# A change to a kernel

A Trainium2 kernel in raw Bass. Each change is traced through the code before it is run; then its result is given, and at the end why.

## The inputs

From the reference program:

~~~python
kernel_name = 'mk_adj_resnorm_d1_adj_r2_4e70a7'
_drawn_inputs = setup_inputs
def setup_inputs(seed: int=0):
    np.random.seed(seed)
    _w = jnp.asarray
    def _rec_inputs():
        import jax
        import jax.numpy as jnp
        _gk = jax.random.key(seed)
        x = -9.806e-05 + 1 * jax.random.normal(jax.random.fold_in(_gk, 1), (8192, 128), jnp.float32)
        _a = jax.random.bernoulli(jax.random.fold_in(_gk, 2), 0.00195312, (8192, 8192))
        _a = jnp.logical_or(_a, jnp.eye(8192, dtype=bool))
        _af = _a.astype(jnp.float32)
        _af = _af * jax.random.uniform(jax.random.fold_in(_gk, 3), (8192, 8192), jnp.float32, 0.05, 1)
        adj = _af
        return (x, adj)
    x, adj = _rec_inputs()
    def _L0_gnn_setup():
        import jax, jax.numpy as jnp
        import numpy as np
        def _lap_mul(A, x):
            d = 1.0 / jnp.sqrt(jnp.sum(A, axis=-1))
            return d[:, None] * (A @ (d[:, None] * x))
        key = jax.random.key(seed)
        k1, k2, k3, k4, k5, k6 = jax.random.split(key, 6)
        N, D_IN, D_OUT = (2048, 128, 128)
        x = jax.random.normal(k1, (N, D_IN), dtype=jnp.float32)
        A = jax.random.uniform(k2, (N, N), dtype=jnp.float32)
        s1 = 1.0 / np.sqrt(D_IN)
        W1 = jax.random.uniform(k3, (D_IN, D_OUT), minval=-s1, maxval=s1, dtype=jnp.float32)
        b1 = jax.random.uniform(k4, (D_OUT,), minval=-s1, maxval=s1, dtype=jnp.float32)
        W2 = jax.random.uniform(k5, (D_IN, D_OUT), minval=-s1, maxval=s1, dtype=jnp.float32)
        b2 = jax.random.uniform(k6, (D_OUT,), minval=-s1, maxval=s1, dtype=jnp.float32)
        return {'x': x, 'A': A, 'W1': W1, 'b1': b1, 'W2': W2, 'b2': b2, 'sigma': 1, 'k': 4}
    _L0_gnn_all = _L0_gnn_setup()
    _L0_gnn_in = {k: v for k, v in _L0_gnn_all.items() if k in ('W1', 'b1', 'W2', 'b2')}
    del _L0_gnn_all
    return {'x': x, 'adj': adj, 'L0_gnn_W1': _L0_gnn_in['W1'], 'L0_gnn_b1': _L0_gnn_in['b1'], 'L0_gnn_W2': _L0_gnn_in['W2'], 'L0_gnn_b2': _L0_gnn_in['b2']}
def setup_inputs(seed=0):
    import zlib
    import numpy as np
    out = dict(_drawn_inputs(seed))
    spreads = {}
    factors = {}
    for name, (base, spread) in spreads.items():
        noise = np.random.default_rng([zlib.crc32(name.encode()), seed]).standard_normal(out[name].shape)
        drawn = base * np.exp(spread * noise) if base else spread * noise
        out[name] = jnp.asarray(drawn.astype(out[name].dtype))
    for name, factor in factors.items():
        out[name] = (out[name] * factor).astype(out[name].dtype)
    return out
~~~

## The kernel

This version passes the check below. Parts that the changes do not touch are left out, as marked.

~~~python
from contextlib import ExitStack
import concourse.bass as bass
from concourse import mybir
F32 = mybir.dt.float32
F32R = mybir.dt.float32r
BF16 = mybir.dt.bfloat16
U32 = mybir.dt.uint32
I32 = mybir.dt.int32
ALU = mybir.AluOpType
ACT = mybir.ActivationFunctionType
AX_X = mybir.AxisListType.X
P = 128
BLK = 512
TPB = BLK // P
GT = 8
KNN = 4
TOP = 8
KEEP = 3
BANKS1 = 6
LAG = 2
EPS_D2 = 1e-10
EPS_LN = 1e-5
ds = bass.ds
def gnn_resnorm(nc, x, xT, adjb, W1, b1, W2, b2, out):
    N, D = x.shape
    NT = N // P
    NB = N // BLK
    NG = NT // GT
    BPG = GT // TPB
    IBS = NB // GT
    QW = 2048
    NQ = N // QW
    HW = 2 * BLK
    NH = N // HW
    NC = NQ * TOP
# ... lines 36 to 42 stand in the diff
        return [(r + KEEP + 1 + k) % NB for k in range(NB)]
    kept_slots = [STREAM + sum(e + 1 for e in range(1, d)) for d in range(1, KEEP + 2)]
    SLOTS1 = kept_slots[KEEP]
    def slot1(r, k):
        if k < PER_ROW:
            use, slot = divmod(r * PER_ROW + k, STREAM)
        else:
            d = k - PER_ROW + 1
            use, at = divmod(r, d + 1)
# ... lines 52 to 68 left out
    for r, jb in pass1:
# ... lines 70 to 78 left out
    with whole:
# ... lines 80 to 82 left out
        def sem(name):
            return whole.enter_context(nc.semaphore(name))
        def psum(name, shape):
            return whole.enter_context(nc.psum_tensor(name, shape, F32))
        sb = maker(whole)
        aggT = sb("aggT", [P, N])
        y1 = sb("y1", [P, NT * D])
        w1 = sb("w1", [P, D])
        w2 = sb("w2", [P, D])
        b1b = sb("b1b", [P, D])
        ident = sb("ident", [P, P])
        ones = sb("ones", [P, P])
        half = sb("half", [P, GT * KNN])
        neghalf = sb("neghalf", [P, GT])
        iota_c = sb("iota_c", [P, NC])
        quarter_at = sb("quarter_at", [P, NC])
        rs_all = sb("rs_all", [P, NT])
        d1_all = sb("d1_all", [P, NT])
        d2_all = sb("d2_all", [P, NT])
        sq_all = sb("sq_all", [P, NT])
        s_all = sb("s_all", [P, NT * KNN])
        nb_all = sb("nb_all", [P, NT * KNN], U32)
# ... lines 105 to 114 stand in the diff
        agg_zeroed = sem("agg_zeroed")
        loaded = [sem(f"loaded{k}") for k in range(SLOTS1)]
        rows_added = sem("rows_added")
# ... lines 118 to 126 left out
        p2_rows = sem("p2_rows")
        usum_ready = sem("usum_ready")
        z_ready = sem("z_ready")
        zstep = sem("zstep")
        z_done = sem("z_done")
# ... lines 132 to 139 stand in the diff
        gram_free = sem("gram_free")
        gram_ready = sem("gram_ready")
        quarter_ready = sem("quarter_ready")
        quarter_keyed = sem("quarter_keyed")
        quarter_free = sem("quarter_free")
        knn_step = sem("knn_step")
        grp_step = sem("grp_step")
        v_ready = sem("v_ready")
# ... lines 148 to 153 stand in the diff
        xg_loaded = sem("xg_loaded")
        xtg_loaded = sem("xtg_loaded")
        psx_ready = sem("psx_ready")
        yw_done = sem("yw_done")
        yw_stored = sem("yw_stored")
        a_loaded = [sem(f"a_loaded{k}") for k in range(IBS * BPG)]
        block_used = sem("block_used")
        prod_ready = sem("prod_ready")
        prod_free = sem("prod_free")
# ... lines 163 to 167 left out
        ofin_ready = sem("ofin_ready")
        fin_ready = sem("fin_ready")
        fin_step = sem("fin_step")
# ... lines 171 to 180 left out
        acc = s1("acc", [P, WB])
        scope.close()
        right = ExitStack()
# ... lines 184 to 202 stand in the diff
        xw_g = s3("xw_g", [P, GT * D])
        stat_h = s3("stat_h", [P, 2, P], F32R)
        stat_l = s3("stat_l", [P, 2, P], F32R)
        cand = s3("cand", [P, 2, NC])
        cand_at = s3("cand_at", [P, GT, NC], U32)
        cand_f = cand_at[:].bitcast(F32)
        pick = s3("pick", [P, GT, NC])
        topv = s3("topv", [P, GT, TOP])
        top_at = s3("top_at", [P, GT, TOP], U32)
        top_f = s3("top_f", [P, GT, KNN])
        nb_f = s3("nb_f", [P, GT, KNN])
# ... lines 214 to 220 stand in the diff
        right.close()
        right = ExitStack()
        sr = maker(right)
        gsum = y1
        rows4 = sr("rows4", [P, 2, 4 * KNN, D], F32, "right")
        idx_c = sr("idx_c", [P, 2, 4 * KNN], U32, "right")
        s_c = sr("s_c", [P, 2, 4 * KNN], F32, "right")
        ofin = sr("ofin", [P, 2, IBS, BLK], F32, "right")
        xb = sr("xb", [P, 2, GT, D], F32, "right")
        res = sr("res", [P, GT, D], F32, "right")
# ... lines 231 to 238 left out
        a_tail = sr("a_tail", [P, IBS * BPG, WB], F32, "right")
# ... lines 240 to 242 left out
        def apart(eng):
            eng.sem_inc(wait_carrier, 1)
# ... lines 245 to 249 left out
        def _(sp):
# ... lines 251 to 259 left out
            for r in range(NB):
                for k, jb in enumerate(columns(r)):
# ... lines 262 to 264 left out
                    sp.dma_start(ring1[:, slot, :], adjb[r, jb]).then_inc(loaded[slot], 16)
                    if r == 0 and k == 0:
                        sp.dma_start(y1[:].rearrange("p (t f) -> p t f", f=D), x_t).then_inc(consts_loaded, 16)
            for m, (ib, jb) in enumerate(pass2):
                if m < R2:
                    slot_free(m, uses1(m))
                else:
                    was_ib, was_jb = pass2[m - R2]
                    if was_jb == NB - 1:
                        sp.wait_ge(p2_rows, was_ib + 1)
                    else:
                        sp.wait_ge(p2_blocks, m - R2 + 1 - was_ib)
                sp.dma_start(ring2[:, m % R2, :], adjb[ib, jb]).then_inc(loaded[m % R2], 16)
            def load_a(g, q, ring, slots):
                s = g * GT + q
                for i in range(IBS * BPG):
                    c, b = divmod(i, BPG)
                    if slots[i] == i and len(set(slots)) == 3:
                        if i == 0:
                            sp.wait_ge(prod_ready, s * IBS + IBS)
                    elif slots[i] != i:
                        sp.wait_ge(block_used, s * IBS + 1)
                    elif b == 0:
                        sp.wait_ge(block_used, s * IBS + c - 1)
                    else:
                        sp.wait_ge(prod_ready, s * IBS + c + 1)
                    sp.dma_start(ring[:, slots[i], :], adjb[q * IBS + c, g * BPG + b]).then_inc(a_loaded[i], 16)
            sp.wait_ge(p2_rows, LONE)
# ... lines 293 to 296 left out
            sp.wait_ge(gram_ready, NH * NT)
            sp.wait_ge(quarter_keyed, NQ * NT)
# ... lines 299 to 302 left out
        def _(pool):
            n = [0]
            def made(ins):
                n[0] += 1
                ins.then_inc(pool_consts, 1)
# ... lines 308 to 320 left out
            with pool.Fori(0, NB) as ib:
                pool.wait_ge(rs_ready, ib + 1)
                pool.tensor_tensor(d1_c[:], rs_c[:], neghalf[:, 0:TPB], ALU.pow).then_inc(d1_ready, 1)
            pool.wait_ge(usum_ready, NB)
            pool.memset(aggT[:], 0.0).then_inc(agg_zeroed, 1)
            def add_squares(t):
                for q in range(NQ):
                    pool.wait_ge(quarter_ready, t * NQ + q + 2)
                    pool.tensor_tensor(keys[:, q, :], keys[:, q, :], sqb[:, q * QW:(q + 1) * QW], ALU.add
                                       ).then_inc(quarter_keyed, 1)
            def store_table(g):
# ... lines 332 to 374 stand in the diff
            pool.wait_ge(yw_stored, 16 * NG)
            with pool.Fori(0, (NT // 4) // 2) as half_s:
                s = half_s * 2
                for par in range(2):
                    pool.wait_ge(gsum_done, s + par + 1)
                    pool.tensor_copy(idx_c[:, par, :], nb_all[:, ds((s + par) * (4 * KNN), 4 * KNN)]
# ... lines 381 to 388 left out
        @block.scalar
        def _(act):
            for count in (gram_free, quarter_ready, ycur_ready):
# ... lines 392 to 398 stand in the diff
                act.activation(rs_c[:], ps_rs[:, 0:TPB], ACT.Copy).then_inc(rs_ready, 1)
                act.activation(rs_all[:, ds(ib * TPB, TPB)], ps_rs[:, 0:TPB], ACT.Copy)
                act.wait_ge(d1_ready, ib + 1)
                for k in range(TPB):
                    ys = y1[:, ds(ib * WB // TPB + k * D, D)]
                    act.activation(ys, ys, ACT.Copy, scale=d1_c[:, k:k + 1])
                act.activation(d1_all[:, ds(ib * TPB, TPB)], d1_c[:], ACT.Copy).then_inc(y1_ready, 1)
            with act.Fori(0, KEEP + 1) as ib:
                row1(ib)
            with act.Fori(0, LONE // BANKS1) as six:
                for k in range(BANKS1):
                    saved = six * BANKS1 + k
                    act.wait_ge(p1_rows, saved + 1)
                    act.activation(aggT[:, ds(saved * BLK, BLK)], banks1[k], ACT.Copy).then_inc(agg_saved, 1)
# ... lines 413 to 425 stand in the diff
                ins.then_inc(stat_ready, 1)
            def scores(t, par, last=False):
                for h in range(NH):
                    act.wait_ge(gram_ready, t * NH + h + 1)
                    q = h // 2
                    if h % 2 == 0:
                        act.wait_ge(quarter_free, t * NQ + q + 1)
                    ins = act.activation(keys[:, q, (h % 2) * HW:(h % 2 + 1) * HW],
                                         gb[:, 2 * (h % 2):2 * (h % 2) + 2, :].rearrange("p a b -> p (a b)"),
                                         ACT.Copy)
                    ins.then_inc(gram_free, 1) if h % 2 == 0 else ins.then_inc(quarter_ready, 1)
                    if h == 0 and not last:
                        stationary(t + 1, 1 - par)
            def load_group(g):
                if not isinstance(g, int) or g > 0:
                    act.wait_ge(yw_stored, 16 * g)
                act.dma_start(xw_g[:], xT[:, ds(g * (GT * P), GT * P)]).then_inc(xtg_loaded, 16)
            def load_x(g):
                act.dma_start(ystage[:], x_t[:, ds(g * GT, GT), :]).then_inc(xg_loaded, 16)
            def exp_group(g):
                act.wait_ge(r_ready, g + 1)
                if not isinstance(g, int) or g > 0:
                    act.wait_ge(ystage_ready, g)
                act.activation(s_g[:].rearrange("p a b -> p (a b)"), r_g[:].rearrange("p a b -> p (a b)"),
                               ACT.Exp, scale=-0.5).then_inc(s_ready, 1)
            def next_rows(g, more=True):
                act.wait_ge(ystage_ready, g + 1)
                act.wait_ge(prod_ready, (g * GT + 1) * IBS)
                act.activation(ycur[:], ystage[:].rearrange("p t f -> p (t f)"), ACT.Copy).then_inc(ycur_ready, 1)
                act.wait_ge(ycur_ready, g + 2)
                if more:
                    load_x(g + 1)
            def group(g, product, first=False, last=False):
                if product:
# ... lines 460 to 468 stand in the diff
                with act.Fori(0, pairs // 2) as half_k:
                    k = half_k * 2
                    scores(g * GT + 2 + k, 0)
                    scores(g * GT + 3 + k, 1)
                if last:
# ... lines 474 to 484 stand in the diff
            with act.Fori(LAG, NG - 1) as g:
# ... lines 486 to 493 stand in the diff
            act.wait_ge(gram_ready, NH * NT)
            act.wait_ge(pool_consts, CONSTS + 1)
            def finish(q, par, more):
# ... lines 497 to 499 left out
                act.dma_start(out_t[:, ds(q * GT, GT), :], y_out[:, par]).then_inc(y_stored[par], 16)
# ... lines 501 to 505 left out
            with act.Fori(0, (GT - 2) // 2) as half_q:
                q = half_q * 2
# ... lines 508 to 512 left out
                act.wait_ge(y_stored[par], 16 * (GT // 2 + 1))
        @block.tensor
        def _(pe):
# ... lines 516 to 522 stand in the diff
                    pe.wait_ge(rows_added, (NB - 1) * (r + 1))
                    if r >= 1:
                        pe.wait_ge(y1_ready, r)
                    for it in range(TPB):
                        for jt in range(TPB):
                            mm = pe.matmul(ps_rs[:, it:it + 1], acc[:, jt * BLK + it * P:jt * BLK + (it + 1) * P],
                                           ones[:, 0:1], start=(jt == 0), stop=(jt == TPB - 1))
                    mm.then_inc(rowsum_ready, 1)
                    continue
                slot, use = slot1(r, columns(r).index(jb))
# ... lines 533 to 535 left out
                if jb >= r:
                    pe.wait_ge(y1_ready, jb + 1)
                for jt in range(TPB):
                    mm = pe.matmul(banks1[r % BANKS1], y1[:, (jb * TPB + jt) * D:(jb * TPB + jt + 1) * D],
# ... lines 540 to 542 left out
                mm.then_inc(p1_rows if done1[r, jb][0] else p1_blocks, 1)
            def z_product(r):
# ... lines 545 to 547 left out
                for it in range(TPB):
                    mm = pe.matmul(ps_z[:, it * D:(it + 1) * D], usum[:, it * P:(it + 1) * P], w1[:],
                                   start=True, stop=True)
                mm.then_inc(z_ready, 1)
            def z_transpose(r):
                pe.wait_ge(z_done, r + 1)
                if r >= 1:
                    pe.wait_ge(zl_done, r)
# ... lines 556 to 569 stand in the diff
                if first and ib >= 1:
# ... lines 571 to 577 stand in the diff
                for z_step, v in z_after.get((ib, jb), ()):
# ... lines 579 to 601 stand in the diff
                        pe.matmul(bank, stat_h[:, par, :], zTh[:, cols], start=True, stop=False)
# ... lines 603 to 675 stand in the diff
            dve.sem_inc(yw_done, 1)
            for r in range(NB):
                before, _ = slot1(r, 0)
                for k in range(1, NB):
# ... lines 680 to 687 left out
                    dve.tensor_tensor(acc[:], ring1[:, before, :] if k == 1 else acc[:], ring1[:, slot, :],
                                      ALU.add).then_inc(rows_added, 1)
            dve.wait_ge(p1_rows, NB)
            dve.wait_ge(consts_loaded, 4 * 16)
            def finish_z(v, ib):
                at = 7 * v
                dve.tensor_copy(d1_z[:], d1_all[:, ds(ib * TPB, TPB)]).then_inc(zstep, 1)
# ... lines 695 to 697 left out
                for it in range(TPB):
                    dve.scalar_tensor_tensor(out=z_c[:, it, :], in0=ps_z[:, it * D:(it + 1) * D],
                                             scalar=d1_z[:, it:it + 1], in1=b1b[:], op0=ALU.mult,
                                             op1=ALU.add).then_inc(zstep, 1)
# ... lines 702 to 706 left out
                for it in range(TPB):
                    ins = dve.tensor_tensor_reduce(out=junk[:, it, :], in0=z_c[:, it, :], in1=z_c[:, it, :],
                                                   scale=1.0, scalar=0.0, op0=ALU.mult, op1=ALU.add,
                                                   accum_out=sq_c[:, it:it + 1])
                ins.then_inc(zstep, 1)
                dve.wait_ge(zstep, at + 7)
                dve.tensor_copy(sq_all[:, ds(ib * TPB, TPB)], sq_c[:]).then_inc(z_done, 1)
                dve.wait_ge(zh_done, v + 1)
                cols = ds(ib * BLK, BLK)
                dve.tensor_tensor(zTl[:, cols], ps_zt, zTh[:, cols].bitcast(F32),
                                  ALU.subtract).then_inc(zl_done, 1)
            for ib in range(LONE, NB):
                v = ib - LONE
                dve.wait_ge(z_ready, v + 1)
                dve.tensor_copy(usum[:], banks1[ib % BANKS1]).then_inc(usum_ready, 1)
                finish_z(v, ib)
            dve.wait_ge(agg_saved, LONE)
            with dve.Fori(0, LONE // 2) as half_two:
                for par in range(2):
# ... lines 726 to 747 stand in the diff
                    dve.wait_ge(quarter_keyed, (g * GT + k) * NQ + q + 1)
                    c8 = cand[:, k % 2, q * TOP:(q + 1) * TOP]
                    apart(dve)
# ... lines 751 to 753 left out
                    dve.max_index(cand_at[:, k, q * TOP:(q + 1) * TOP], c8, keys[:, q, :]
                                  ).then_inc(quarter_free, 1)
                dve.max(topv[:, k, :], cand[:, k % 2, :]).then_inc(knn_step, 1)
# ... lines 757 to 767 stand in the diff
                    dve.wait_ge(r_ready, g)
                dve.wait_ge(knn_step, (g * GT + GT) * (NQ + 1))
                sq = sq_all[:, ds(g * GT, GT)].unsqueeze(2).to_broadcast([P, GT, KNN])
                dve.scalar_tensor_tensor(out=v_g[:], in0=topv[:, :, 0:KNN], scalar=-2.0, in1=sq,
                                         op0=ALU.mult, op1=ALU.add).then_inc(grp_step, 1)
                dve.wait_ge(grp_step, at + 1)
                dve.tensor_scalar(v_g[:], v_g[:], 0.0, EPS_D2, ALU.max, ALU.add).then_inc(v_ready, 1)
# ... lines 775 to 777 left out
                dve.tensor_tensor(cand_f, cand_f, quarter_at[:].unsqueeze(1).to_broadcast([P, GT, NC]),
                                  ALU.add).then_inc(grp_step, 1)
                dve.wait_ge(grp_step, at + 4)
                for k in range(KNN):
# ... lines 782 to 787 left out
                    dve.tensor_tensor(pick[:], pick[:], cand_f, ALU.mult).then_inc(grp_step, 1)
                    dve.wait_ge(grp_step, at + 6 + 3 * k)
                    dve.tensor_reduce(nb_f[:, :, k], pick[:], AX_X, ALU.add).then_inc(grp_step, 1)
# ... lines 791 to 820 stand in the diff
                dve.tensor_copy(s_c[:, par, :], s_all[:, ds(s * (4 * KNN), 4 * KNN)]).then_inc(scal_ready, 1)
                dve.wait_ge(scal_ready, s + 1)
                dve.wait_ge(gathered[par], (s - par) * (4 * KNN * 8) + 16 * 4 * KNN)
                for k in range(KNN):
                    if k:
                        dve.wait_ge(gs_step, s * 3 + k)
                    for i in range(4):
                        to = gsum[:, ds(s * (4 * D) + i * D, D)]
                        j = i * KNN + k
                        if k == 0:
                            ins = dve.tensor_scalar(to, rows4[:, par, j, :], s_c[:, par, j:j + 1], None, ALU.mult)
                        else:
                            ins = dve.scalar_tensor_tensor(out=to, in0=rows4[:, par, j, :],
# ... lines 834 to 860 stand in the diff
                dve.wait_ge(gsum_done, 2 * q + 4)
                if not isinstance(q, int) or q > 0:
# ... lines 863 to 869 stand in the diff
                    dve.wait_ge(b2_loaded, 16)
# ... lines 871 to 877 stand in the diff
                                                   in1=xb[:, par, i, :], op0=ALU.mult, op1=ALU.add)
                ins.then_inc(norm_step, 1)
                dve.wait_ge(norm_step, at + 3)
                for i in range(GT):
                    ins = dve.bn_stats(stats[:, i, :], res[:, i, :])
                ins.then_inc(norm_step, 1)
                dve.wait_ge(norm_step, at + 4)
                apart(dve)
                for i in range(GT):
                    ins = dve.bn_aggr(mv[:, i, :], stats[:, i, :])
                ins.then_inc(var_ready, 1)
# ... lines 889 to 892 left out
                for i in range(GT):
                    ins = dve.tensor_scalar(y_out[:, par, i, :], res[:, i, :], mv[:, i, 0:1], rstd[:, i:i + 1],
                                            ALU.subtract, ALU.mult)
                ins.then_inc(y_ready, 1)
# ... lines 897 to 929 left out
~~~

## The check

Each version is built for the chip and then run in the instruction-level simulator with its race detector on. The run must end, and the outputs must be finite and agree with the reference within bounds. A version can fail by a data race, a semaphore race, a deadlock, NaN or inf, wrong values, a read of memory that it has not written, or a refusal by the build. The simulator fills memory that was never written with NaN and refuses most reads of bytes that still belong to an earlier tile.

## Change 1, to the kernel above

~~~diff
--- before.py
+++ after.py
@@ -36,7 +36,7 @@
     STREAM = 7
     PER_ROW = NB - KEEP
     LONE = NB - 1 - KEEP
-    R2 = 6
+    R2 = 4
     WB = TPB * BLK
     assert D == P and IBS == 2 and NB == 16 and NG > LAG + 1 and LONE % BANKS1 == 0
     def columns(r):
@@ -105,10 +105,10 @@
         rs_c = sb("rs_c", [P, TPB])
         d1_c = sb("d1_c", [P, TPB])
         gb = psum("gb", [P, 4, BLK])
-        pp = psum("pp", [P, 2, BLK])
-        px = psum("px", [P, 2, BLK])
+        pp = psum("pp", [P, 2, IBS, BLK])
+        px = pp[:, 1]
         ps_rs, ps_z, ps_zt = (gb[:, k, :] for k in range(3))
-        banks1 = [px[:, 0, :], px[:, 1, :], gb[:, 3, :], pp[:, 1, :], gb[:, 1, :], gb[:, 2, :]]
+        banks1 = [px[:, 0, :], px[:, 1, :], gb[:, 3, :], pp[:, 0, 1, :], gb[:, 1, :], gb[:, 2, :]]
         consts_loaded = sem("consts_loaded")
         pool_consts = sem("pool_consts")
         wait_carrier = sem("wait_carrier")
@@ -132,8 +132,7 @@
         zt_ready = sem("zt_ready")
         zh_done = sem("zh_done")
         zl_done = sem("zl_done")
-        sq_step = sem("sq_step")
-        diag_ready = sem("diag_ready")
+        zsq_ready = sem("zsq_ready")
         sqb_ready = sem("sqb_ready")
         sqb_done = sem("sqb_done")
         stat_ready = sem("stat_ready")
@@ -148,6 +147,7 @@
         r_ready = sem("r_ready")
         s_ready = sem("s_ready")
         pool_step = sem("pool_step")
+        d2_ready = sem("d2_ready")
         ystage_ready = sem("ystage_ready")
         ycur_ready = sem("ycur_ready")
         nb_ready = sem("nb_ready")
@@ -184,19 +184,20 @@
         sr = maker(right)
         zTh = sr("zTh", [P, N], F32R, "right")
         zTl = sr("zTl", [P, N], F32R, "right")
+        sqb = sr("sqb", [P, N], F32, "right")
         scope = ExitStack()
         s2 = maker(scope)
         ring2 = s2("ring2", [P, R2, WB])
         usum = s2("usum", [P, BLK])
         z_c = s2("z_c", [P, TPB, D])
         junk = s2("junk", [P, TPB, D])
+        zsq = s2("zsq", [P, BLK])
         d1_z = s2("d1_z", [P, TPB])
         sq_c = s2("sq_c", [P, TPB])
         scope.close()
         scope = ExitStack()
         s3 = maker(scope)
         keys = y1[:, :].rearrange("p (s w) -> p s w", w=QW)
-        sqb = sr("sqb", [P, N], F32, "right")
         a_ring = s3("a_ring", [P, 3, WB])
         ycur = s3("ycur", [P, GT * D])
         ystage = s3("ystage", [P, GT, D])
@@ -214,7 +215,6 @@
         v_g = s3("v_g", [P, GT, KNN])
         r_g = s3("r_g", [P, GT, KNN])
         s_g = s3("s_g", [P, GT, KNN])
-        sq_c4 = s3("sq_c4", [P, 2, TPB])
         sum_a = s3("sum_a", [P, GT])
         sum_b = s3("sum_b", [P, GT])
         d2_g = s3("d2_g", [P, GT])
@@ -332,43 +332,51 @@
                 pool.wait_ge(yw_done, g + 2)
                 pool.dma_start(yw_t[:, ds(g * GT, GT), :], xw_g[:].rearrange("p (t f) -> p t f", f=D)
                                ).then_inc(yw_stored, 16)
-            def weights(g):
+            def distance_root(g):
                 pool.wait_ge(v_ready, g + 1)
                 pool.tensor_tensor(r_g[:].rearrange("p a b -> p (a b)"), v_g[:].rearrange("p a b -> p (a b)"),
                                    half[:], ALU.pow).then_inc(r_ready, 1)
+            def row_weights(g):
                 pool.wait_ge(s_ready, g + 1)
                 pool.tensor_copy(s_all[:, ds(g * (GT * KNN), GT * KNN)], s_g[:].rearrange("p a b -> p (a b)"))
                 pool.tensor_tensor(sum_a[:], s_g[:, :, 0], s_g[:, :, 1], ALU.add).then_inc(pool_step, 1)
                 pool.tensor_tensor(sum_b[:], s_g[:, :, 2], s_g[:, :, 3], ALU.add).then_inc(pool_step, 1)
-                pool.wait_ge(pool_step, 5 * g + 2)
+                pool.wait_ge(pool_step, 4 * g + 2)
                 pool.tensor_tensor(sum_a[:], sum_a[:], sum_b[:], ALU.add).then_inc(pool_step, 1)
-                pool.wait_ge(pool_step, 5 * g + 3)
+                pool.wait_ge(pool_step, 4 * g + 3)
                 pool.tensor_tensor(sum_b[:], sum_a[:], rs_all[:, ds(g * GT, GT)], ALU.add).then_inc(pool_step, 1)
-                pool.wait_ge(pool_step, 5 * g + 4)
+                pool.wait_ge(pool_step, 4 * g + 4)
                 pool.wait_ge(yw_done, g + 1)
-                pool.tensor_tensor(d2_g[:], sum_b[:], neghalf[:], ALU.pow).then_inc(pool_step, 1)
-                pool.wait_ge(pool_step, 5 * g + 5)
+                pool.tensor_tensor(d2_g[:], sum_b[:], neghalf[:], ALU.pow).then_inc(d2_ready, 1)
+            def scaled_rows(g):
+                pool.wait_ge(d2_ready, g + 1)
                 pool.tensor_copy(d2_all[:, ds(g * GT, GT)], d2_g[:])
                 pool.wait_ge(xg_loaded, 16 * (g + 1))
                 pool.tensor_tensor(ystage[:], ystage[:], d2_g[:].unsqueeze(2).to_broadcast([P, GT, D]),
                                    ALU.mult).then_inc(ystage_ready, 1)
-            def group(g, first=False, second=False):
+            def group(g, first=False):
                 add_squares(g * GT)
                 add_squares(g * GT + 1)
                 if not first:
-                    if not second:
-                        store_table(g - 2)
-                    weights(g - 1)
-                with pool.Fori(2, GT) as k:
+                    distance_root(g - 1)
+                add_squares(g * GT + 2)
+                if not first:
+                    row_weights(g - 1)
+                add_squares(g * GT + 3)
+                if not first:
+                    scaled_rows(g - 1)
+                with pool.Fori(4, GT) as k:
                     add_squares(g * GT + k)
-            pool.wait_ge(sqb_done, NB + 2)
+                if not first:
+                    store_table(g - 1)
+            pool.wait_ge(sqb_done, NB)
             group(0, first=True)
-            group(1, second=True)
-            with pool.Fori(2, NG) as g:
+            with pool.Fori(1, NG) as g:
                 group(g)
-            store_table(NG - 2)
-            weights(NG - 1)
+            distance_root(NG - 1)
+            row_weights(NG - 1)
             store_table(NG - 1)
+            scaled_rows(NG - 1)
             pool.wait_ge(gram_ready, NH * NT)
             pool.memset(eps_c[:], EPS_LN).then_inc(pool_consts, 1)
             pool.wait_ge(nb_ready, NG)
@@ -392,7 +400,6 @@
                 act.sem_inc(count, 1)
             for count in y_stored:
                 act.sem_inc(count, 16)
-            act.sem_inc(sqb_done, 2)
             act.wait_ge(consts_loaded, 4 * 16)
             def row1(ib):
                 act.wait_ge(rowsum_ready, ib + 1)
@@ -413,13 +420,18 @@
                     row1(saved + (KEEP + 1))
             act.wait_ge(rowsum_ready, NB)
             act.wait_ge(p1_rows, NB)
-            def high_part(v, ib):
+            def high_part(v, ib, par):
                 act.wait_ge(zt_ready, v + 2)
+                act.activation(zsq[:], ps_zt, ACT.Square).then_inc(zsq_ready, 1)
                 act.activation(zTh[:, ds(ib * BLK, BLK)], ps_zt, ACT.Copy).then_inc(zh_done, 1)
-            with act.Fori(0, NB - LONE) as v:
-                high_part(v, v + LONE)
-            with act.Fori(0, LONE) as ib:
-                high_part(ib + (NB - LONE), ib)
+                act.wait_ge(sqb_ready, v + 1)
+                act.activation(sqb[:, ds(ib * BLK, BLK)], px[:, par, :], ACT.Copy, scale=-0.5).then_inc(sqb_done, 1)
+            with act.Fori(0, (NB - LONE) // 2) as half_v:
+                for par in range(2):
+                    high_part(half_v * 2 + par, half_v * 2 + (LONE + par), par)
+            with act.Fori(0, LONE // 2) as half_b:
+                for par in range(2):
+                    high_part(half_b * 2 + (NB - LONE + par), half_b * 2 + par, par)
             def stationary(t, par):
                 for dst, src in ((stat_h, zTh), (stat_l, zTl)):
                     ins = act.activation(dst[:, par, :], src[:, ds(t * P, P)].bitcast(F32), ACT.Copy)
@@ -460,9 +472,7 @@
                     next_rows(g - LAG)
                 scores(g * GT, 0)
                 scores(g * GT + 1, 1)
-                if first:
-                    load_x(0)
-                else:
+                if not first:
                     exp_group(g - 1)
                     load_group(g - 1)
                 pairs = GT - 2 if not last else GT - 4
@@ -474,11 +484,8 @@
                     scores(g * GT + GT - 2, 0)
                     scores(g * GT + GT - 1, 1, last=True)
             act.wait_ge(zl_done, NB)
-            with act.Fori(0, NB // 2) as half_b:
-                for par in range(2):
-                    b = half_b * 2 + par
-                    act.wait_ge(sqb_ready, b + 3)
-                    act.activation(sqb[:, ds(b * BLK, BLK)], px[:, par, :], ACT.Copy).then_inc(sqb_done, 1)
+            act.wait_ge(p2_rows, LONE)
+            load_x(0)
             stationary(0, 0)
             group(0, False, first=True)
             group(1, False)
@@ -486,8 +493,8 @@
                 group(g, True)
             group(NG - 1, True, last=True)
             next_rows(NG - 2)
+            load_group(NG - 1)
             exp_group(NG - 1)
-            load_group(NG - 1)
             next_rows(NG - 1, more=False)
             def norm_load(q, par):
                 act.dma_start(xb[:, par], x_t[:, ds(q * GT, GT), :]).then_inc(xb_loaded[par], 16)
@@ -516,7 +523,6 @@
             pe.wait_ge(pool_consts, CONSTS)
             for count in (z_ready, zt_ready):
                 pe.sem_inc(count, 1)
-            pe.sem_inc(sqb_ready, 2)
             begun = set()
             for r, jb in pass1:
                 if jb is None:
@@ -556,14 +562,22 @@
                 for it in range(TPB):
                     mm = pe.transpose(ps_zt[:, it * P:(it + 1) * P], z_c[:, it, :], ident[:])
                 mm.then_inc(zt_ready, 1)
+            def z_squares(r):
+                pe.wait_ge(zsq_ready, r + 1)
+                if r >= 2:
+                    pe.wait_ge(sqb_done, r - 1)
+                mm = pe.matmul(px[:, r % 2, :], ones[:], zsq[:], start=True, stop=True)
+                mm.then_inc(sqb_ready, 1)
             FULL = NB - LONE
             z_after = {}
             for v in range(FULL):
                 z_after.setdefault((0, KEEP + 1 + 3 * v), []).append((z_product, v))
-                z_after.setdefault((0, KEEP + 3 + 3 * v), []).append((z_transpose, v))
+                z_after.setdefault((0, KEEP + 2 + 3 * v), []).append((z_transpose, v))
+                z_after.setdefault((0, KEEP + 3 + 3 * v), []).append((z_squares, v))
             for ib in range(1, LONE):
                 z_after.setdefault((ib, ib + KEEP + 1), []).append((z_product, FULL + ib - 1))
-                z_after.setdefault((ib, min(ib + KEEP + 3, NB - 1)), []).append((z_transpose, FULL + ib - 1))
+                z_after.setdefault((ib, min(ib + KEEP + 2, NB - 1)), []).append((z_transpose, FULL + ib - 1))
+                z_after.setdefault((ib, min(ib + KEEP + 3, NB - 1)), []).append((z_squares, FULL + ib - 1))
             pe.wait_ge(agg_saved, LONE)
             for m, (ib, jb) in enumerate(pass2):
                 first = jb == ib + KEEP + 1
@@ -571,7 +585,7 @@
                     pe.wait_ge(usum_ready, FULL + ib - 1)
                 pe.wait_ge(loaded[m % R2], 16 * (uses1(m % R2) + m // R2 + 1))
                 for jt in range(TPB):
-                    mm = pe.matmul(pp[:, ib % 2, :], y1[:, (jb * TPB + jt) * D:(jb * TPB + jt + 1) * D],
+                    mm = pe.matmul(pp[:, 0, ib % 2, :], y1[:, (jb * TPB + jt) * D:(jb * TPB + jt + 1) * D],
                                    ring2[:, m % R2, jt * BLK:(jt + 1) * BLK],
                                    start=(first and jt == 0), stop=(jb == NB - 1 and jt == TPB - 1))
                 mm.then_inc(p2_rows if jb == NB - 1 else p2_blocks, 1)
@@ -579,23 +593,15 @@
                     z_step(v)
             z_product(NB - 1)
             z_transpose(NB - 1)
-            with pe.Fori(0, NB // 2) as half_b:
-                for par in range(2):
-                    b = half_b * 2 + par
-                    pe.wait_ge(diag_ready, b + 1)
-                    pe.wait_ge(sqb_done, b + 1)
-                    mm = pe.matmul(px[:, par, :], ones[:], ystage[:, par * TPB:(par + 1) * TPB, :].rearrange(
-                        "p a b -> p (a b)"), start=True, stop=True)
-                    mm.then_inc(sqb_ready, 1)
+            z_squares(NB - 1)
             pe.wait_ge(zl_done, NB)
             pe.sem_inc(prod_ready, IBS)
-            def scores(t, par):
-                pe.wait_ge(stat_ready, t + 1)
-                for h in range(NH):
+            def score_quarter(t, par, q):
+                for h in range(2 * q, 2 * q + 2):
                     if h % 2 == 0:
-                        pe.wait_ge(gram_free, t * NQ + h // 2 + 1)
+                        pe.wait_ge(gram_free, t * NQ + q + 1)
                     else:
-                        pe.wait_ge(quarter_ready, t * NQ + h // 2 + 1)
+                        pe.wait_ge(quarter_ready, t * NQ + q + 1)
                     for c in range(2):
                         bank = gb[:, 2 * (h % 2) + c, :]
                         cols = slice((2 * h + c) * BLK, (2 * h + c + 1) * BLK)
@@ -603,73 +609,80 @@
                         pe.matmul(bank, stat_h[:, par, :], zTl[:, cols], start=False, stop=False)
                         mm = pe.matmul(bank, stat_l[:, par, :], zTh[:, cols], start=False, stop=True)
                     mm.then_inc(gram_ready, 1)
-            def product(s, c, tail=False, last=False):
-                if last:
-                    pe.wait_ge(ofin_ready, (s - (NG - 1) * GT - 1) * IBS + c + 1)
-                else:
-                    pe.wait_ge(prod_free, s * IBS + c + 1)
-                for b in range(BPG):
-                    i = c * BPG + b
-                    a = (a_tail if tail else a_ring)[:, i if tail else i % 3, :]
-                    pe.wait_ge(a_loaded[i], (s + 1) * 16)
-                    for jt in range(TPB):
-                        k = b * TPB + jt
-                        mm = pe.matmul(pp[:, c, :], ycur[:, k * D:(k + 1) * D], a[:, jt * BLK:(jt + 1) * BLK],
-                                       start=(k == 0), stop=(k == GT - 1))
-                    mm.then_inc(prod_ready if b == BPG - 1 else block_used, 1)
-            def x_w2(g):
+            def a_block(s, par, i, tail=False, last=False):
+                c, b = divmod(i, BPG)
+                if b == 0:
+                    if last:
+                        pe.wait_ge(ofin_ready, (s - (NG - 1) * GT - 2) * IBS + c + 1)
+                    else:
+                        pe.wait_ge(prod_free, s * IBS + c + 1)
+                a = (a_tail if tail else a_ring)[:, i if tail else i % 3, :]
+                pe.wait_ge(a_loaded[i], (s + 1) * 16)
+                for jt in range(TPB):
+                    k = b * TPB + jt
+                    mm = pe.matmul(pp[:, par, c, :], ycur[:, k * D:(k + 1) * D], a[:, jt * BLK:(jt + 1) * BLK],
+                                   start=(k == 0), stop=(k == GT - 1))
+                mm.then_inc(prod_ready if b == BPG - 1 else block_used, 1)
+            def x_w2(g, banks):
                 pe.wait_ge(xtg_loaded, 16 * (g + 1))
-                pe.wait_ge(yw_done, g + 1)
                 for k in range(GT):
-                    mm = pe.matmul(px[:, k // TPB, (k % TPB) * D:(k % TPB + 1) * D], xw_g[:, k * P:(k + 1) * P],
+                    mm = pe.matmul(banks[:, k // TPB, (k % TPB) * D:(k % TPB + 1) * D], xw_g[:, k * P:(k + 1) * P],
                                    w2[:], start=True, stop=True)
                 mm.then_inc(psx_ready, 1)
+            def tile(g, k, par, product):
+                pe.wait_ge(stat_ready, g * GT + k + 1)
+                for q in range(NQ):
+                    score_quarter(g * GT + k, par, q)
+                    if product:
+                        if q == 0:
+                            pe.wait_ge(ycur_ready, g - LAG + 2)
+                        a_block((g - LAG) * GT + k, par, q)
+            def group(g, product, first=False):
+                with pe.Fori(0, GT // 2 - 1) as half_k:
+                    for par in range(2):
+                        tile(g, half_k * 2 + par, par, product)
+                tile(g, GT - 2, 0, product)
+                if not first:
+                    if product:
+                        pe.wait_ge(prod_free, ((g - LAG) * GT + GT - 2) * IBS + IBS)
+                    x_w2(g - 1, px)
+                    if product:
+                        pe.wait_ge(yw_done, g + 1)
+                tile(g, GT - 1, 1, product)
+            assert IBS * BPG == NQ
+            group(0, False, first=True)
+            group(1, False)
+            with pe.Fori(LAG, NG) as g:
+                group(g, True)
+            pe.wait_ge(quarter_ready, NQ * NT + 1)
+            pe.wait_ge(gram_free, NQ * NT + 1)
+            x_w2(NG - 1, gb[:, 2:4, :])
+            def tail_step(s, par, last=False):
+                for i in range(IBS * BPG):
+                    a_block(s, par, i, tail=True, last=last)
+            pe.wait_ge(ycur_ready, NG - LAG + 2)
             with pe.Fori(0, GT // 2) as half_k:
-                k = half_k * 2
-                scores(k, 0)
-                scores(k + 1, 1)
-            with pe.Fori(0, GT // 2) as half_k:
-                k = half_k * 2
-                scores(k + GT, 0)
-                scores(k + GT + 1, 1)
-            x_w2(0)
-            with pe.Fori(LAG, NG) as g:
-                with pe.Fori(0, GT // 2) as half_k:
-                    k = half_k * 2
-                    for par in range(2):
-                        scores(g * GT + k + par, par)
-                        pe.wait_ge(ycur_ready, g - LAG + 2)
-                        for c in range(IBS):
-                            product((g - LAG) * GT + k + par, c)
-                x_w2(g - 1)
-            pe.wait_ge(ycur_ready, NG - LAG + 2)
-            for c in range(IBS):
-                product((NG - LAG) * GT, c, tail=True)
-            x_w2(NG - 1)
-            with pe.Fori(1, GT) as k:
-                for c in range(IBS):
-                    product((NG - LAG) * GT + k, c, tail=True)
+                for par in range(2):
+                    tail_step(half_k * 2 + ((NG - LAG) * GT + par), par)
             def last_product(q, par):
                 pe.wait_ge(ofin_ready, IBS * (q + 1))
                 pe.wait_ge(fin_step, q + 1)
                 for c in range(IBS):
                     for it in range(TPB):
-                        mm = pe.matmul(px[:, c, it * D:(it + 1) * D], ofin[:, par, c, it * P:(it + 1) * P],
-                                       w2[:], start=True, stop=True)
+                        mm = pe.matmul(gb[:, 2 * par + c, it * D:(it + 1) * D],
+                                       ofin[:, par, c, it * P:(it + 1) * P], w2[:], start=True, stop=True)
                 mm.then_inc(fin_ready, 1)
-            end = (NG - 1) * GT
+            def last_step(q, par, last):
+                for i in range(IBS * BPG):
+                    if i == BPG and (last or par):
+                        last_product(q - 1, 1 - par)
+                    a_block(q + (NG - 1) * GT, par, i, tail=True, last=last)
             pe.wait_ge(ycur_ready, NG + 1)
-            product(end, 0, True)
-            product(end, 1, True)
-            product(end + 1, 0, True, True)
-            last_product(0, 0)
-            product(end + 1, 1, True, True)
+            last_step(0, 0, False)
+            last_step(1, 1, False)
             with pe.Fori(1, GT // 2) as half_q:
-                q = half_q * 2
                 for par in range(2):
-                    product(q + end + par, 0, True, True)
-                    last_product(q + par - 1, 1 - par)
-                    product(q + end + par, 1, True, True)
+                    last_step(half_q * 2 + par, par, True)
             last_product(GT - 1, 1)
         @block.vector
         def _(dve):
@@ -726,22 +739,11 @@
                     ib = half_two * 2 + par
                     dve.wait_ge(p2_rows, ib + 1)
                     dve.wait_ge(z_ready, ib + (NB - LONE + 1))
-                    dve.tensor_tensor(usum[:], pp[:, par, :], aggT[:, ds(ib * BLK, BLK)],
+                    dve.tensor_tensor(usum[:], pp[:, 0, par, :], aggT[:, ds(ib * BLK, BLK)],
                                       ALU.add).then_inc(usum_ready, 1)
                     finish_z(ib + (NB - LONE), ib)
-            dve.wait_ge(p2_rows, LONE)
-            with dve.Fori(0, NB // 2) as half_b:
-                for par in range(2):
-                    b = half_b * 2 + par
-                    dve.wait_ge(sqb_ready, b + 1)
-                    dve.tensor_copy(sq_c4[:, par, :], sq_all[:, ds(b * TPB, TPB)]).then_inc(sq_step, 1)
-                    dve.wait_ge(sq_step, b + 1)
-                    for k in range(TPB):
-                        ins = dve.tensor_scalar(ystage[:, par * TPB + k, :], ident[:], sq_c4[:, par, k:k + 1],
-                                                -0.5, ALU.mult, ALU.mult)
-                    ins.then_inc(diag_ready, 1)
             dve.sem_inc(quarter_free, NQ)
-            dve.sem_inc(prod_free, IBS)
+            dve.sem_inc(prod_free, 2 * IBS)
             def neighbours(g, k):
                 at = (g * GT + k) * (NQ + 1)
                 for q in range(NQ):
@@ -757,11 +759,11 @@
                 dve.wait_ge(knn_step, at + NQ + 1)
                 apart(dve)
                 dve.max_index(top_at[:, k, :], topv[:, k, :], cand[:, k % 2, :])
-            def add_product(s, q, c):
+            def add_product(s, q, c, par):
                 dve.wait_ge(prod_ready, s * IBS + c + 1 + IBS)
                 cols = q * IBS * BLK + c * BLK
                 cols = ds(cols, BLK) if not isinstance(cols, int) else slice(cols, cols + BLK)
-                dve.tensor_tensor(aggT[:, cols], aggT[:, cols], pp[:, c, :], ALU.add).then_inc(prod_free, 1)
+                dve.tensor_tensor(aggT[:, cols], aggT[:, cols], pp[:, par, c, :], ALU.add).then_inc(prod_free, 1)
             def distances(g):
                 at = g * 16
                 if not isinstance(g, int) or g > 0:
@@ -791,30 +793,30 @@
                 dve.wait_ge(grp_step, at + 16)
                 dve.tensor_copy(nb_all[:, ds(g * (GT * KNN), GT * KNN)], nb_f[:].rearrange("p a b -> p (a b)")
                                 ).then_inc(nb_ready, 1)
-            def table_rows(g):
+            def table_rows(g, banks):
                 dve.wait_ge(psx_ready, g + 1)
-                dve.wait_ge(ystage_ready, g + 1)
+                dve.wait_ge(d2_ready, g + 1)
                 for c in range(2):
                     ins = dve.tensor_tensor(
                         xw_g[:, c * BLK:(c + 1) * BLK].rearrange("p (t f) -> p t f", f=D),
-                        px[:, c, :].rearrange("p (t f) -> p t f", f=D),
+                        banks[:, c, :].rearrange("p (t f) -> p t f", f=D),
                         d2_g[:, c * TPB:(c + 1) * TPB].unsqueeze(2).to_broadcast([P, TPB, D]), ALU.mult)
                 ins.then_inc(yw_done, 1)
-            def group(g, product):
+            def group(g, product, first=False):
                 for k in range(GT):
                     neighbours(g, k)
                     if product:
                         for c in range(IBS):
-                            add_product((g - LAG) * GT + k, k, c)
+                            add_product((g - LAG) * GT + k, k, c, k % 2)
+                    if k == GT - 2 and not first:
+                        table_rows(g - 1, px)
                 distances(g)
             dve.wait_ge(pool_consts, CONSTS)
-            group(0, False)
+            group(0, False, first=True)
+            dve.wait_ge(agg_zeroed, 1)
             group(1, False)
-            table_rows(0)
-            dve.wait_ge(agg_zeroed, 1)
             with dve.Fori(LAG, NG) as g:
                 group(g, True)
-                table_rows(g - 1)
             dve.wait_ge(gram_ready, NH * NT)
             dve.sem_inc(gsum_done, 2)
             def sum_neighbours(s, par):
@@ -834,27 +836,21 @@
                                                            scalar=s_c[:, par, j:j + 1], in1=to,
                                                            op0=ALU.mult, op1=ALU.add)
                     ins.then_inc(gsum_done if k == KNN - 1 else gs_step, 1)
-            s0 = (NG - LAG) * GT
-            add_product(s0, 0, 0)
-            add_product(s0, 0, 1)
-            table_rows(NG - 1)
+            def step(q, par):
+                for c in range(IBS):
+                    add_product(q + (NG - LAG) * GT, q, c, par)
+            table_rows(NG - 1, gb[:, 2:4, :])
             dve.wait_ge(yw_done, NG + 1)
-            dve.sem_inc(fin_step, 1)
-            sum_neighbours(0, 0)
-            add_product(s0 + 1, 1, 0)
-            add_product(s0 + 1, 1, 1)
-            sum_neighbours(1, 1)
-            with dve.Fori(1, GT // 2) as half_q:
-                q = half_q * 2
+            dve.sem_inc(fin_step, 2)
+            with dve.Fori(0, GT // 2) as half_q:
                 for par in range(2):
-                    add_product(q + s0 + par, q + par, 0)
-                    add_product(q + s0 + par, q + par, 1)
-                    sum_neighbours(q + par, par)
+                    step(half_q * 2 + par, par)
+                    sum_neighbours(half_q * 2 + par, par)
             def complete(q, par):
                 for c in range(IBS):
                     dve.wait_ge(prod_ready, (q + (NG - 1) * GT) * IBS + c + 1 + IBS)
                     dve.tensor_tensor(ofin[:, par, c, :], aggT[:, ds(q * (IBS * BLK) + c * BLK, BLK)],
-                                      pp[:, c, :], ALU.add).then_inc(ofin_ready, 1)
+                                      pp[:, par, c, :], ALU.add).then_inc(ofin_ready, 1)
             def norm(q, par):
                 at = q * 5
                 dve.wait_ge(fin_ready, q + 1)
@@ -863,7 +859,7 @@
                     dve.wait_ge(y_ready, q)
                 for c in range(IBS):
                     ins = dve.tensor_tensor(res[:, c * TPB:(c + 1) * TPB, :].rearrange("p t f -> p (t f)"),
-                                            px[:, c, :], gsum[:, ds(q * (GT * D) + c * BLK, BLK)], ALU.add)
+                                            gb[:, 2 * par + c, :], gsum[:, ds(q * (GT * D) + c * BLK, BLK)], ALU.add)
                 ins.then_inc(fin_step, 1)
                 dve.tensor_copy(d2_f[:], d2_all[:, ds(q * GT, GT)]).then_inc(norm_step, 1)
                 if isinstance(q, int) and q == 0:
@@ -871,7 +867,7 @@
                 dve.wait_ge(xb_loaded[par], (q - par) * 8 + 16)
                 dve.tensor_tensor(xb[:, par], xb[:, par], b2b[:].unsqueeze(1).to_broadcast([P, GT, D]),
                                   ALU.add).then_inc(norm_step, 1)
-                dve.wait_ge(fin_step, q + 2)
+                dve.wait_ge(fin_step, q + 3)
                 dve.wait_ge(norm_step, at + 2)
                 for i in range(GT):
                     ins = dve.scalar_tensor_tensor(out=res[:, i, :], in0=res[:, i, :], scalar=d2_f[:, i:i + 1],
~~~

### Trace

1. Hunks in order.
 - R2 goes 6 to 4.
 - `pp` becomes [P,2,2,512] and `px` is `pp[:, 1]`; `banks1[3]` is `pp[:,0,1]`.
 - New semaphores `zsq_ready` and `d2_ready`; `sq_step` and `diag_ready` are gone.
 - `sqb` is allocated in phase 2, `zsq` is added to s2, and `sq_c4` is dropped.
 - Pool splits `weights` into `distance_root`, `row_weights` and `scaled_rows`, and stores tables one group sooner.
 - ACT `high_part` also makes squares and `sqb`; `load_x(0)` and `load_group(NG-1)` move.
 - PE gains `z_squares`, products interleaved per quarter on `pp[:,par]`, a moved `x_w2`, and a tail using `gb`.
 - DVE: `prod_free` pre-increment 4, `table_rows` at k=6, `fin_step` pre-increment 2, and `norm` reads `gb`.

2. PSUM: gb 4 banks plus pp 2·2·2048 B = 4 banks makes 8. Every `banks1` entry is one whole bank, and the six are distinct (px0, px1, gb3, pp01, gb1, gb2).

3. SBUF. s2: 32768 + 4·2048 + 32 = 40992 B, plus right 3·32768 = 98304, gives 139296. s3: a_ring 24576, ycur/ystage/xw_g 12288, stat 2048, cand 256, cand_at and pick 2048, top and small tiles over 1000, so over 42000 plus the same right 98304. The s3 peak existed before and loses `sq_c4`, so s2 stays below it.

4. Ring2 with 4 slots. m=0..3 wait for the ring1 slot; m=4 waits on block m-4=0; the last m waits on `pass2[m-4]`. PE waits `16 * (uses1(m % R2) + m // R2 + 1)`, and SP uses the same modulus. `usum`, `z_c`, `junk` and `zsq` now lie where ring1 slot 4 was. DVE waits `p1_rows, NB` first; ACT waits `rowsum_ready, NB` and `p1_rows, NB` before `zsq` and `sqb`. All ring1 reads are behind those.

5. Can `z_squares` clobber an unread pass-1 bank? v=0 writes px0 = banks1[12%6]. It needs `zsq_ready` 1, hence `zt_ready`, hence `z_done` 1, after the `usum` copy from px0. v=1 writes px1 = banks1[13%6], likewise after its copy. Row ib=1 of pass 2 writes pp01 = banks1[15%6] after `usum_ready` 4, which is v=3. No overlap remains.

6. `z_squares` loop. r=0,1 need no bank wait. r=2 waits `sqb_done` 1 (px0 read by v=0); r=15 waits 14 (v=13, px1). ACT waits `sqb_ready, v + 1` before the next `high_part`, so `zsq` is not overwritten before the matmul ends. `sqb_done` ends at 16 = NB, which pool awaits. PE placements: (0,4),(0,5),(0,6) for v=0; row 11 has only column 15, where product, transpose, squares are appended in that order; v=15 follows explicitly. `high_part(v)` needs only `z_squares(v-1)`, earlier on PE, so there is no cycle.

7. ps_zt: ACT reads it twice; DVE waits `zh_done` on the second read. The Trainium skill (PSUM page) gives ScalarE a strict FIFO queue, and the increment sits on the later activation, so the bank reads do not coincide. Values: ones.T @ z² sums features per node on all partitions, and scale -0.5 gives what the diagonal matmul gave, up to fp32 rounding against `sq_all`. The gram already carries such rounding.

8. s3 reuse. `ystage` starts at 28672, inside ring2 slot 3. `load_x(0)` follows `p2_rows, LONE`, after the last matmul read. `cand` lies over `zsq`: DVE writes it after `quarter_keyed`, behind pool's `sqb_done, NB`, behind `z_squares(15)`. `stat_h` and `xw_g` cover junk, usum and z_c, closed by `zl_done, NB`.

9. Product buffers. `prod_free` holds 4 + adds. Block (s,c) waits 2s+c+1, meaning add (s-2,c) is done. s=0: 1; s=1,c=1: 4; both unused banks. Group 5, k=3: s=27, c=0 waits 55, so 51 adds, indices through 50 = (25,0). s is 8(g-2)+k, so its parity equals `par` on both engines. `a_loaded` and `block_used` counts per s are unchanged at 2 and 2.

10. px shared by odd products and `x_w2`. At g=2, PE waits `prod_free` 14, so 10 adds, s=4 and 5 included: px is free. It then waits `yw_done` 3, from `table_rows(1)`, before tile 7. At g=1 there is no such wait; can product s=1 hit px before `table_rows(0)` reads it? Tile 17 quarter 0 first waits `gram_free` 69. That needs ACT tile 16 quarter 3, which waited `quarter_free` 68, given by DVE tile 15, after `table_rows(0)` in DVE order. Closed.

11. Pool cycle for g=1: squares t=8,9; root waits `v_ready` 1 from `distances(0)`; ACT exp follows scores(9); t=10; `row_weights` waits `s_ready` 1 and `yw_done` 1 (pre-incremented); t=11; `scaled_rows` waits `xg_loaded` 16; t=12..15; store waits `yw_done` 2. `table_rows(0)` needs `psx_ready` 1 and `d2_ready` 1, both available by then. `load_group(1)` in group 2 waits `yw_stored` 16, already issued. `pool_step` gains exactly 4 per g: waits 2,3,4, then 6,7,8. d2_g is rewritten only after `yw_done, g + 1`, which covers `table_rows(g-1)`.

12. `next_rows(NG-2)` needs `ystage_ready` 7 and `prod_ready` 98 = 2+96, given by s=47 in group 7. `load_group(7)` waits `yw_stored` 112, from store 6 at the end of pool group 7. `x_w2(7)` uses gb2 and gb3 after `quarter_ready` and `gram_free` 257, both 1+256. DVE `table_rows(7)` waits `d2_ready` 8, from exp after that load. Storing before `scaled_rows(7)` waits only on this table. No circle. `d2_all` no longer follows `table_rows`, but `norm` is behind `ycur_ready` 9, which needs `ystage_ready` 8, raised after that copy in pool's sequence.

13. Final steps. s=56,57 wait up to `prod_free` 116 = 4+112 adds, which steps 0..7 reach. q≥2 waits `ofin_ready` 2(q-2)+c+1: same-parity pp banks read. `last_product(q)` waits `fin_step` q+1 = 2+(q-1): `norm(q-2)` has read the same gb pair; `norm` waits q+3 on its own increment. `last_step(1)` calls `last_product(0)`, needing `complete(0)`, whose products are done. gb2 and gb3 were read by `table_rows(7)` earlier on DVE. The loop interleaving `complete` and `norm` is left out but untouched.

14. `aggT`: the wait on `agg_zeroed` now precedes group 1; the first add is in group 2. All new matmuls are fp32 from SBUF to PSUM, and pool touches SBUF only.

15. No fault is found. The riskiest new access is the s=1 product into px after `table_rows(0)` with no direct wait, closed by the `quarter_free` to `gram_free` chain. The forecast is a pass, with residual risk in the unprinted tail loop.

Verdict before the run: it passes the check (chance of passing: 84 in 100).

### Result

The version failed with a data race.

~~~text
PsumBankConflict: PSUM bank conflict (core 0): PE WRITE(pp) and the earlier DVE READ(pp) both use PSUM bank 6, partitions 0-31, and nothing orders them: the earlier instruction is DVE instruction #781 and engine PE is only synchronized with DVE instructions through #776.
Prior Instruction I-7838 : DVE TensorTensor wait:S[prod_ready]>=R[DVE_tmp_7835] out=[dt.float32@aggT_set+5120:[[8192, 128], [1, 512]]] in=[dt.float32@aggT_set+5120:[[8192, 128], [1, 512]], dt.float32@pp_set+1024:[[2048, 128], [1, 512]]] op=AluOpType.add  update:S[prod_free]++1
Current Instruction I-5611 :  PE Matmult wait:S[xtg_loaded]>=R[PE_tmp_5608] out=[dt.float32@pp_set+1024:[[2048, 128], [1, 128]]] in=[dt.float32@w2_set:[[128, 128], [1, 128]], dt.float32@xw_g_set:[[1024, 128], [1, 128]]] start_tensor_calc=True stop_tensor_calc=True tile_size=(128, 128) tile_position=(0, 0) 
~~~

## Trying a fix

PE's write to `pp_set+1024` comes from `x_w2(g - 1, px)`, since `px = pp[:, 1]`. DVE's read is an `add_product`: `aggT_set+5120` is q = 5, c = 0, thus index 10 at g = 2.

`x_w2` runs after tile k = 6. DVE pre-increments `prod_free` by 4. The change's new line `pe.wait_ge(prod_free, ((g - LAG) * GT + GT - 2) * IBS + IBS)` waits for 14, hence 10 adds, indices 0 to 9, ending at s = 4. Step 10 has the count right but wrongly includes s = 5; both its adds are unordered with the write.

A repair must cover 12 adds, a count of 16, in every product group. The wait itself is the place, because `x_w2` keeps its position and banks. The other printed `prod_free` waits already allow for 4.

~~~diff
--- before.py
+++ after.py
@@ -645,5 +645,5 @@
                 if not first:
                     if product:
-                        pe.wait_ge(prod_free, ((g - LAG) * GT + GT - 2) * IBS + IBS)
+                        pe.wait_ge(prod_free, ((g - LAG) * GT + GT - 2) * IBS + 2 * IBS)
                     x_w2(g - 1, px)
                     if product:
~~~

At g = 2 the wait becomes 16, so both adds of s = 5 have read `px` before `x_w2` writes it; later groups shift by 16. No deadlock arises: those adds need only tile 5's scores and products, already issued by PE, and come before `table_rows(g - 1)`, which PE awaits next anyway. No space or increment changes. The risk left is a hidden second fault, perhaps in the tail or its unprinted loop. Chance of passing: 86 in 100.

The patched version passed the check.

The run confirms the recount: with `2 * IBS` no further fault shows in the simulator, though the patched version was not run on a chip. It cures the race; the only new ordering holds `x_w2` back until the s=5 adds are done.

"a count of 16, in every product group" holds at g=2 only; g=3 needs 32. Nor do the adds "need only tile 5's scores and products": `neighbours` also waits `quarter_keyed` from pool.

## Why change 1 failed

The rule comes from the Trainium skill's PSUM page: a TensorE write and a VectorE read of one bank and quadrant must be ordered. Without that, a chip can raise a collision error and return wrong data, and an early overwrite would feed wrong sums to `aggT`; the harm depends on timing.

Before the change `px` and `pp` were separate tensors, so `x_w2` never met a product's bank.

The trace in hindsight. Step 10 went wrong. It visited the exact wait and wrote "PE waits `prod_free` 14, so 10 adds, s=4 and 5 included: px is free." The number 5 was included without counting. Step 9 had the right method, "51 adds, indices through 50 = (25,0)"; applied here, ten adds have indices through 9 = (4,1). The wait of `a_block` for s=6 also reaches only 14, so it gives nothing more.

Step 15 then named the s=1 product after `table_rows(0)` as the riskiest access. That chain does close, through `gram_free` 69 and `quarter_free` 68. The open direction was the reverse one, `x_w2` after the s=5 adds. Step 15's "No fault is found" rests on the miscount, which the patched version corrects in one line.

Four smaller statements in the trace are also false, though the conclusions drawn from them hold. Step 6 says that `high_part(v)` needs only `z_squares(v-1)`; it also waits `zt_ready, v + 2` for `z_transpose(v)` and, before its last copy, `sqb_ready, v + 1` for `z_squares(v)`. Step 9 gives `a_loaded` a count of 2 per s; there are four such semaphores, and each gains 16 once per s. Its "both unused banks" were used before, by pass 2 and by `x_w2(0)`, the latter being the case that step 10 then closes. Step 12 reverses a relation: it is `table_rows(7)` that no longer follows the copy into `d2_all`, since it now waits for `d2_ready` in place of `ystage_ready`.

To carry over. When a matmul writes a PSUM bank and quadrant that another engine also reads, every earlier read there must be ordered before the write, by a direct wait or by a chain of waits. Where the wait is on a semaphore with an initial credit, subtract the credit and convert the remainder to the index of the last completed read. Then compare that with the last earlier read of the bank.
